# A change to a kernel

A Trainium2 kernel in raw Bass. Each change is traced through the code before it is run; then its result is given, and at the end why.

## The inputs

From the reference program:

~~~python
kernel_name = 'mk_prb_d1_jaxref_r8_747e66'
_drawn_inputs = setup_inputs
def setup_inputs(seed: int=0):
    np.random.seed(seed)
    _w = jnp.asarray
    def _L0_attn_setup():
        import jax, jax.numpy as jnp
        import numpy as np
        D_MODEL = 128
        NUM_HEADS = 16
        D_K = D_MODEL // NUM_HEADS
        BATCH, SEQ = (2, 256)
        key = jax.random.key(seed)
        k = jax.random.split(key, 5)
        std = np.sqrt(2.0 / (D_MODEL + D_MODEL)).astype(np.float32)
        return {'x': jax.random.normal(k[0], (BATCH, SEQ, D_MODEL), dtype=jnp.float32), 'WQ': jax.random.normal(k[1], (D_MODEL, D_MODEL), dtype=jnp.float32) * std, 'WK': jax.random.normal(k[2], (D_MODEL, D_MODEL), dtype=jnp.float32) * std, 'WV': jax.random.normal(k[3], (D_MODEL, D_MODEL), dtype=jnp.float32) * std, 'WO': jax.random.normal(k[4], (D_MODEL, D_MODEL), dtype=jnp.float32) * std}
    _L0_attn_in = _L0_attn_setup()
    def _L0_ffn_setup():
        import jax, jax.numpy as jnp
        import numpy as np
        FEATURES = 128
        D_IN = 128
        def fp8_gemm_optimized(x, input_scale, kernel, kernel_scale):
            s_in = input_scale[0]
            s_k = kernel_scale[0]
            x_q = (x.astype(jnp.float32) / s_in).astype(jnp.float8_e4m3fn)
            k_q = (kernel.astype(jnp.float32) / s_k).astype(jnp.float8_e4m3fn)
            y = jnp.dot(x_q.astype(jnp.float32), k_q.astype(jnp.float32), preferred_element_type=jnp.float32)
            return y * (s_in * s_k)
        key = jax.random.key(seed)
        kx, kk, kb = jax.random.split(key, 3)
        x = jax.random.normal(kx, (4, 1024, D_IN), dtype=jnp.float32)
        limit = np.sqrt(6.0 / (D_IN + FEATURES)).astype(np.float32)
        kernel = jax.random.uniform(kk, (D_IN, FEATURES), dtype=jnp.float32, minval=-limit, maxval=limit).astype(jnp.bfloat16)
        input_scale = jnp.ones((1,), dtype=jnp.float32)
        kernel_scale = jnp.ones((1,), dtype=jnp.float32)
        bias = jnp.zeros((FEATURES,), dtype=jnp.bfloat16)
        return {'x': x, 'kernel': kernel, 'input_scale': input_scale, 'kernel_scale': kernel_scale, 'bias': bias}
    _L0_ffn_in = _L0_ffn_setup()
    _d = {'L0_attn_x': _L0_attn_in['x'], 'L0_attn_WQ': _L0_attn_in['WQ'], 'L0_attn_WK': _L0_attn_in['WK'], 'L0_attn_WV': _L0_attn_in['WV'], 'L0_attn_WO': _L0_attn_in['WO'], 'L0_ffn_kernel': _L0_ffn_in['kernel'], 'L0_ffn_input_scale': _L0_ffn_in['input_scale'], 'L0_ffn_kernel_scale': _L0_ffn_in['kernel_scale'], 'L0_ffn_bias': _L0_ffn_in['bias']}
    _x0 = _d['L0_attn_x']
    _d['L0_attn_x'] = jax.random.normal(jax.random.fold_in(jax.random.key(seed), 1), (2, 1024, 128), dtype=_x0.dtype)
    del _x0
    return _d
def setup_inputs(seed=0):
    import zlib
    import numpy as np
    out = dict(_drawn_inputs(seed))
    spreads = {'L0_ffn_bias': (0.0, 0.1)}
    factors = {}
    for name, (base, spread) in spreads.items():
        noise = np.random.default_rng([zlib.crc32(name.encode()), seed]).standard_normal(out[name].shape)
        drawn = base * np.exp(spread * noise) if base else spread * noise
        out[name] = jnp.asarray(drawn.astype(out[name].dtype))
    for name, factor in factors.items():
        out[name] = (out[name] * factor).astype(out[name].dtype)
    return out
~~~

## The kernel

This version passes the check below. Parts that the changes do not touch are left out, as marked.

~~~python
import concourse.bass as bass
from concourse import mybir
from contextlib import ExitStack
fp32 = mybir.dt.float32
bf16 = mybir.dt.bfloat16
fp8 = mybir.dt.float8e4
u32 = mybir.dt.uint32
ALU = mybir.AluOpType
ACT = mybir.ActivationFunctionType
AX = mybir.AxisListType
B, S, D = 2, 1024, 128
H = 16
DK = D // H
J = 4
GB = H // J
NG = B * GB
T = S // 128
C = 512
NC = S // C
TC = C // 128
NP = 3
SPLIT_ROWS = NP * NP * DK
PAD_ROWS = 96
MAX_ROWS = PAD_ROWS + NP
VW = 32
MASKED = -3.0e38
EPS = 1e-5
SCALE = float(DK) ** -0.5
BF16_ONES = 1.0019378662109375
FP8_TOP = 240.0
OVERFLOW = 7.3e35
P_RING = 6
FX = B * S // NG
FIRST = 4
A_FIRST = 2
S_RING = 2
A_RING = 3
UNUSED = A_RING + 1
def score_steps():
    steps = []
    for c in range(NC):
# ... lines 42 to 49 left out
        steps.append((c, [(256 * j, j, first + 2, 256, 256, True) for j in range(J)]))
    return steps
def max_units():
    units = []
    for pair in (0, 2):
        for j in (pair, pair + 1):
            units.append((0, [(0, j, 3, 0, 4, True, None)]))
        for j in (pair, pair + 1):
            units.append((0, [(0, j, 2, 0, 3, True, None), (384, j, 0, 0, 1, True, None)]))
        units.append((0, [(256 * n, pair + n, 1, 0, 2, True, None) for n in range(2)]))
    for pair in (0, 2):
        for j in (pair, pair + 1):
            for i in range(4, 8):
                units.append((1, [(0, j, i, 0, 4, False, 0)]))
            units.append((1, [(0, j, 7, 4, 4, True, 1)]))
            units.append((1, [(0, j, 6, 4, 3, True, 1), (384, j, 4, 4, 1, True, 1)]))
        units.append((1, [(256 * n, pair + n, 5, 4, 2, True, 1) for n in range(2)]))
    return units
STEPS = score_steps()
MASKED_STEPS = [n for n, (_, pieces) in enumerate(STEPS) if pieces[0][5]]
NSTEP = len(STEPS)
UNITS = max_units()
N0 = sum(c == 0 for c, _ in UNITS)
TURN = "turn"
RING = UNITS[:N0 + 4] + [(TURN, 0)] + [*UNITS[N0 + 4:], (TURN, 1)]
RING_ADD = -len(RING) % A_RING
NR = len(RING) + RING_ADD
Q0_FREE = sum(c == 0 for c, _ in STEPS)
K0_FREE = Q0_FREE + 2 * TC
VALUES = {}
_s = 0
while _s < NSTEP:
    _n = 1 if _s + 1 == NSTEP or STEPS[_s + 1][0] != STEPS[_s][0] else 2
    VALUES[_s + _n - 1 + 2] = list(range(_s, _s + _n))
    _s += _n
O0_DONE = Q0_FREE - 1 + 2
def values_place(place):
    return place if place < NSTEP + 2 else place - NSTEP
def value_pieces(place):
    return sorted(((step, p) for step in VALUES.get(place, []) for p in STEPS[step][1]),
                  key=lambda e: (e[1][2], e[0], e[1][1]))
def spread_units():
    spots, at = [], 0
    for place in range(A_FIRST, NSTEP + A_FIRST):
        at += sum(piece[4] for piece in STEPS[place % NSTEP][1])
        spots.append((at, (place, 0)))
        for m, (_, piece) in enumerate(value_pieces(values_place(place))):
            at += piece[4] * PV_COST
            spots.append((at, (place, m + 1)))
    need = [TURN_COST if unit[0] == TURN else sum(128 * p[4] + 64 for p in unit[1]) for unit in RING]
    where, spent = {}, 0
    for n in range(len(RING)):
        due = at * SPAN * spent / sum(need)
        where.setdefault(min(spot for spot in spots if spot[0] >= due)[1], []).append(n)
        spent += need[n]
    return where
PV_COST = 1.25
TURN_COST = 800
SPAN = 1.0
SPREAD = spread_units()
def attention_kernel(nc, x, wq, wk, wv, wo, wf, s_in, s_k, bias, out):
    ctx = ExitStack()
    with ctx:
        def sb(name, shape, dt):
            return ctx.enter_context(nc.sbuf_tensor(name, shape, dt))
        def sem(name):
            return ctx.enter_context(nc.semaphore(name))
        parts_dram = nc.dram_tensor("parts_dram", (2, NC, NG, DK, NP, J, C), bf16, kind="Internal").ap()
        raw_dram = nc.dram_tensor("raw_dram", (NG, 128, S), fp32, kind="Internal").ap()
# ... lines 119 to 122 left out
        std = sb("std", [128, B * T], fp32)
        rstd = sb("rstd", [128, B * T], fp32)
        eps = sb("eps", [128, 1], fp32)
        w_sb = sb("w_sb", [128, 4, D], fp32)
        w_qk = sb("w_qk", [128, 2, D], fp32)
        wf_sb = sb("wf_sb", [128, D], bf16)
        bias_sb = sb("bias_sb", [128, D], bf16)
        scales = sb("scales", [128, 2], fp32)
        inverse = sb("inverse", [128, 2], fp32)
        half_inverse = sb("half_inverse", [128, 2], fp32)
        scale_both = sb("scale_both", [128, 1], fp32)
        identf = sb("identf", [128, 128], fp32)
        mask_qk = sb("mask_qk", [128, C], bf16)
        xnT = sb("xnT", [128, B * S], fp32)
        parts = sb("parts", [128, 2, NP, B * S], bf16)
        rest = sb("rest", [128, 2, C], fp32)
        qk1 = sb("qk1", [128, 2, S], fp32)
        v_all = sb("v_all", [128, NG, T, 32], fp32)
        xq = sb("xq", [128, B * S], bf16)
        kq = sb("kq", [128, D], bf16)
        f_x = sb("f_x", [128, FX], bf16)
        f_a = sb("f_a", [128, FX], fp32)
        f_b = sb("f_b", [128, FX], fp32)
        f_c = sb("f_c", [128, FX], fp32)
        f8_big = sb("f8_big", [128, FX], fp8)
        f8_small = sb("f8_small", [128, FX], fp8)
        qr = sb("qr", [128, 2, NC, J, C], bf16)
        kr = sb("kr", [128, 2, NC, J, C], bf16)
        vr = sb("vr", [128, 2, T, J, VW], fp32)
        probs = sb("probs", [128, P_RING, 2 * C], fp32)
        part_min = sb("part_min", [128, J * TC, 2], fp32)
        unused = sb("unused", [128, UNUSED, 2, C], bf16)
        neg_max = sb("neg_max", [128, NC, J * TC], fp32)
        max_rest = sb("max_rest", [J * TC, 128], fp32)
        max_parts = sb("max_parts", [J * TC, NC, NP, 128], bf16)
        raw_sb = sb("raw_sb", [128, NC, C], fp32)
        att = sb("att", [128, NC * B, C], fp32)
        sums = sb("sums", [128, NC * B, C], fp32)
        y_sb = sb("y_sb", [128, NC * B, TC, D], bf16)
        ffn = sb("ffn", [128, B * T, D], bf16)
        y_out = sb("y_out", [128, NC * B, TC, D], fp32)
        ps = ctx.enter_context(nc.psum_tensor("ps", [128, 8, C], fp32))
        ps_scores = ps[:, 0:4, :].rearrange("p (s b) c -> p s (b c)", s=S_RING)
        ps_max = ps[:, 4:7, :]
        ps_out = ps[:, 7, :]
        x_loaded = [sem(f"x_loaded{n}") for n in range(B * NC)]
        w_loaded = sem("w_loaded")
        f_loaded = sem("f_loaded")
        w_turned = sem("w_turned")
        consts_zero = sem("consts_zero")
        consts = sem("consts")
        rows_set = sem("rows_set")
        norm = sem("norm")
        std_ready = sem("std_ready")
        eps_set = sem("eps_set")
        xn_ready = sem("xn_ready")
        turned = sem("turned")
# ... lines 180 to 196 left out
        probs_ready = sem("probs_ready")
        probs_masked = sem("probs_masked")
        mask_begun = sem("mask_begun")
        max_begun = sem("max_begun")
        probs_free = sem("probs_free")
        out_ready = sem("out_ready")
        out_free = sem("out_free")
        raw_stored = [sem(f"raw_stored{c}") for c in range(NC)]
        bank_ready = sem("bank_ready")
        bank_free = sem("bank_free")
        max_ready = sem("max_ready")
        max_chain = sem("max_chain")
        max_split = sem("max_split")
        max_rows = [sem(f"max_rows{c}") for c in range(NC)]
        factors_ready = sem("factors_ready")
        quantised = sem("quantised")
        ffn_ready = sem("ffn_ready")
        ffn_scaled = sem("ffn_scaled")
        ffn_done = sem("ffn_done")
        att_loaded = [sem(f"att_loaded{n}") for n in range(NC * B)]
        att_ready = sem("att_ready")
        fin_chain = sem("fin_chain")
        y_ready = sem("y_ready")
        y_used = sem("y_used")
        y_out_ready = sem("y_out_ready")
        out_stored = sem("out_stored")
        block = ctx.enter_context(nc.Block())
        x_tiles = x.rearrange("b (t p) d -> b p t d", p=128)
        out_tiles = out.rearrange("b (t p) d -> b p t d", p=128)
        NLOOP = (NG - 2) // 2
        def store_part(eng, t, b, c, p, done):
            eng.dma_start(parts_dram[t, c, b * GB:(b + 1) * GB, :, p, :, :].rearrange("g d j t -> (g d) j t"),
                          parts[:, t, p, b * S + c * C:b * S + (c + 1) * C]).then_inc(done, 16)
        @block.sync
        def _(sp):
            for n in range(B * NC):
                sp.dma_start(xs[:, n * TC:(n + 1) * TC, :], x_tiles[n // NC][:, (n % NC) * TC:(n % NC + 1) * TC, :]
                             ).then_inc(x_loaded[n], 16)
                if n == 0:
                    for m, w in enumerate((wq, wk, wv)):
                        sp.dma_start(w_sb[:, m, :], w).then_inc(w_loaded, 16)
            for n, w in enumerate((s_in, s_k)):
                sp.dma_start(scales[:, n:n + 1], w.rearrange("(a n) -> a n", a=1).broadcast_to([128, 1])).then_inc(f_loaded, 16)
# ... lines 240 to 242 left out
            def load_rows(G, s, c, what):
                for r in range(NP):
                    o = NP * DK * r
                    if "q" in what:
                        sp.dma_start(qr[o:o + NP * DK, s, c, :, :],
                                     parts_dram[0, c, G].rearrange("d p j t -> (d p) j t")).then_inc(rows_loaded[s][c], 16)
                    if "k" in what:
                        sp.dma_start(kr[o:o + NP * DK, s, c, :, :].rearrange("a j t -> a (j t)"),
                                     parts_dram[1, c, G, :, r].rearrange("d j t -> d (j t)").unsqueeze(1)
                                     .broadcast_to([DK, NP, J * C])).then_inc(rows_loaded[s][c], 16)
            def store_raw(G, c, done):
                sp.wait_ge(out_free, done + 1)
                sp.dma_start(raw_dram[G, :, c * C:(c + 1) * C], raw_sb[:, c, :]).then_inc(raw_stored[c], 16)
            def store_max_rows(G, s, c):
                sp.wait_ge(max_split, NC * G + c + 1)
                for p in range(NP):
                    sp.dma_start(qr[PAD_ROWS + p:PAD_ROWS + p + 1, s, c, :, :].rearrange("a j t -> a (j t)"),
                                 max_parts[:, c, p, :]).then_inc(max_rows[c], 16)
            def group(G, s, loads, maxima):
                if loads:
                    sp.wait_ge(scores_ready, NSTEP * G + Q0_FREE)
                    load_rows(G + 2, s, 0, "q")
                store_raw(G, 0, NC * G + 1)
                if maxima:
                    store_max_rows(G + 1, 1 - s, 0)
                if loads:
                    sp.wait_ge(scores_ready, NSTEP * G + K0_FREE)
                    load_rows(G + 2, s, 0, "k")
                if loads:
                    sp.wait_ge(scores_ready, NSTEP * (G + 1))
                    load_rows(G + 2, s, 1, "qk")
                store_raw(G, 1, NC * G + 2)
                if maxima:
                    store_max_rows(G + 1, 1 - s, 1)
            for t in range(2):
                for p in range(NP):
                    sp.wait_ge(part_ready, NP * t + p + 1)
                    store_part(sp, t, 0, 0, p, stored[0])
            sp.wait_ge(rows_set, 2)
            for c in range(NC):
                sp.wait_ge(stored[c], 16 * 2 * NP)
                load_rows(0, 0, c, "qk")
            store_max_rows(0, 0, 0)
            for c in range(NC):
                load_rows(1, 1, c, "qk")
            for t in range(2):
                for p in range(NP):
                    if p < 2:
                        sp.wait_ge((qk1_ready, middle_ready)[p], (2 * (NC - 1) + t + 1, t + 1)[p])
                    else:
                        sp.wait_ge(low_ready, t + 1)
                    for c in range(NC):
                        store_part(sp, t, 1, c, p, row1_stored)
            store_max_rows(0, 0, 1)
            sp.wait_ge(row1_stored, 16 * 2 * NP * NC)
            with sp.Fori(0, NLOOP) as it:
                for s in range(2):
                    group(2 * it + s, s, True, True)
            group(NG - 2, 0, False, True)
            def load_att(b, c):
                src = raw_dram[b * GB:(b + 1) * GB, :, c * C:(c + 1) * C].rearrange("g (j r) t -> (g j) r t", j=J)
                n = b * NC + c
                sp.dma_start(att[:, n, :], src[:, 0:DK, :]).then_inc(att_loaded[n], 16)
                sp.dma_start(sums[:, n, :], src[:, DK:2 * DK, :]).then_inc(att_loaded[n], 16)
# ... lines 307 to 312 left out
            def store_out(n):
                sp.wait_ge(y_out_ready, n + 1)
                b, c = divmod(n, NC)
                sp.dma_start(out_tiles[b, :, c * TC:(c + 1) * TC, :], y_out[:, n, :, :]).then_inc(out_stored, 16)
# ... lines 317 to 321 left out
            store_out(2)
            store_out(3)
            sp.wait_ge(out_stored, 16 * NC * B)
        @block.gpsimd
        def _(pool):
            pool.memset(identf[:], 0.0).then_inc(consts_zero, 1)
            pool.memset(mask_qk[:], 0.0).then_inc(consts_zero, 1)
            pool.wait_ge(consts_zero, 2)
            pool.affine_select(out=identf[:], in_=identf[:], compare_op=ALU.not_equal, fill=1.0, base=0,
                               pattern=[[-1, 128]], channel_multiplier=1).then_inc(consts, 1)
            pool.affine_select(out=mask_qk[:, C - 128:], in_=mask_qk[:, C - 128:], compare_op=ALU.is_ge, fill=MASKED,
                               base=0, pattern=[[-1, 128]], channel_multiplier=1).then_inc(consts, 1)
            pool.wait_ge(consts, 2)
            pool.memset(kr[64:128].rearrange("p s c j t -> p (s c j t)").bitcast(fp32), BF16_ONES).then_inc(rows_set, 1)
            pool.wait_ge(rows_set, 1)
            pool.memset(qr[64:PAD_ROWS].rearrange("p s c j t -> p (s c j t)").bitcast(u32), 0).then_inc(rows_set, 1)
            pool.wait_ge(rows_set, 2)
            pool.memset(vr[:], 1.0).then_inc(rows_set, 1)
            def quantise(src, dst, n):
                w = src.shape[1]
                pool.tensor_scalar(f_a[:, 0:w], src, half_inverse[:, n:n + 1], FP8_TOP, ALU.mult, ALU.min)
                pool.drain()
                pool.tensor_scalar(f_a[:, 0:w], f_a[:, 0:w], -FP8_TOP, None, ALU.max)
                pool.drain()
                pool.tensor_copy(f8_big[:, 0:w], f_a[:, 0:w], saturate=False)
                pool.drain()
                pool.tensor_copy(f_c[:, 0:w], f8_big[:, 0:w])
                pool.drain()
                pool.tensor_scalar(f_b[:, 0:w], f_c[:, 0:w], -0.5, 0.5, ALU.max, ALU.min)
                pool.drain()
                pool.tensor_tensor(f_c[:, 0:w], f_c[:, 0:w], f_b[:, 0:w], ALU.subtract)
                pool.drain()
                pool.tensor_scalar(f_c[:, 0:w], f_c[:, 0:w], 2.0, None, ALU.mult)
                pool.drain()
                pool.tensor_scalar(f_a[:, 0:w], src, inverse[:, n:n + 1], 1.0, ALU.mult, ALU.min)
                pool.drain()
                pool.tensor_scalar(f_a[:, 0:w], f_a[:, 0:w], -1.0, None, ALU.max)
# ... lines 359 to 364 left out
                pool.drain()
                return pool.tensor_tensor(dst, f_c[:, 0:w], f_a[:, 0:w], ALU.add)
            for t in range(2):
                for p in range(NP):
                    pool.wait_ge(part_ready, NC * NP + NP * t + p + 1)
                    store_part(pool, t, 0, 1, p, stored[1])
            pool.wait_ge(f_loaded, 16 * 5)
            pool.wait_ge(factors_ready, 3)
            quantise(wf_sb[:], kq[:], 1)
            for t in range(2):
                pool.wait_ge(qk1_ready, 2 * (NC - 1) + t + 1)
                pool.tensor_tensor(qk1[:, t, :], qk1[:, t, :], parts[:, t, 0, S:2 * S], ALU.subtract).then_inc(rest1_ready, 1)
            for t in range(2):
                pool.wait_ge(middle_ready, t + 1)
                pool.tensor_tensor(parts[:, t, 2, S:2 * S], qk1[:, t, :], parts[:, t, 1, S:2 * S], ALU.subtract
                                   ).then_inc(low_ready, 1)
            def mask_probs(G, step):
                c, pieces = STEPS[step]
                blocks = probs[:, step % P_RING, :]
                if len(pieces) == 2:
                    views = [blocks.rearrange("p (a b) -> p a b", a=2)[:, :, 0:128]]
                elif pieces[1][0] == 384:
                    views = [half.rearrange("p (a b) -> p a b", b=128)[:, 0:4:3, :] for half in (blocks[:, 0:C], blocks[:, C:2 * C])]
                else:
                    views = [blocks.rearrange("p (a b) -> p a b", a=4)[:, :, 0:128]]
                pool.wait_ge(probs_ready, NSTEP * G + step + 1)
                pool.sem_inc(mask_begun, 1)
                for view in views:
                    last = pool.affine_select(out=view, in_=view, compare_op=ALU.is_ge, fill=0.0, base=0,
                                              pattern=[[0, view.shape[1]], [1, 128]], channel_multiplier=-1)
                last.then_inc(probs_masked, 1)
            def quantise_share(n):
                pool.tensor_copy(f_x[:], xnT[:, bass.ts(n, FX)])
                pool.drain()
                return quantise(f_x[:], xq[:, bass.ts(n, FX)], 0)
            def add_bias(n):
                pool.wait_ge(ffn_scaled, n + 1)
                pool.tensor_tensor(ffn[:, n * TC:(n + 1) * TC, :], y_sb[:, n, :, :],
                                   bias_sb[:, :].unsqueeze(1).broadcast_to([128, TC, D]), ALU.add).then_inc(ffn_done, 1)
            def group(G, final_share=False, last=False):
                for step in MASKED_STEPS:
                    if step >= FIRST:
                        mask_probs(G, step)
                    if step == Q0_FREE - 1:
                        if not last:
                            done = quantise_share(G + 1)
                            if final_share:
                                done.then_inc(quantised, 1)
                        else:
                            for n in range(B * NC):
                                add_bias(n)
                if not last:
                    for step in range(FIRST):
                        mask_probs(G + 1, step)
# ... lines 419 to 428 left out
        def _(act):
            def take_std(n):
                act.wait_ge(norm, n + 1)
                act.activation(std[:, n * TC:(n + 1) * TC], moments[:, n * TC:(n + 1) * TC, 1], ACT.Sqrt,
                               bias=eps[:, 0:1]).then_inc(std_ready, 1)
            def take_xnT(n):
                act.wait_ge(turned, n + 1)
                act.activation(xnT[:, n * C:(n + 1) * C], ps[:, TURN_BANKS[n], :], ACT.Copy).then_inc(xnT_ready, 1)
            def take_qk(n):
                for t, ready in enumerate((q_ready, k_ready)):
                    bank = ps[:, PREP_BANKS[n][t], :]
                    act.wait_ge(ready, n + 1)
                    hi = act.activation(parts[:, t, 0, n * C:(n + 1) * C], bank, ACT.Copy)
                    if n < NC:
                        hi.then_inc(hi_ready, 1)
                    else:
                        act.activation(qk1[:, t, (n - NC) * C:(n - NC + 1) * C], bank, ACT.Copy).then_inc(qk1_ready, 1)
            def take_v(n):
                b, c = divmod(n, NC)
                act.wait_ge(v_ready, n + 1)
                act.activation(v_all[:, b * GB:(b + 1) * GB, c * TC:(c + 1) * TC, :],
                               ps[:, PREP_BANKS[n][2], :].rearrange("p (t g e) -> p g t e", t=TC, g=GB), ACT.Copy
                               ).then_inc(v_copied, 1)
            act.wait_ge(eps_set, 1)
            take_std(0)
            act.wait_ge(w_loaded, 48)
# ... lines 455 to 474 left out
            def exp_step(G, n, step):
                act.wait_ge(scores_ready, n + 1)
                act.wait_ge(probs_free, n + 1)
                act.activation(probs[:, step % P_RING, :], ps_scores[:, step % S_RING, :], ACT.Exp,
                               scale=SCALE).then_inc(probs_ready, 1)
            def copy_v(G, s):
                act.activation(vr[:, s, :, :, 0:DK],
                               v_all[:, G, :, :].rearrange("p t (j d) -> p t j d", j=J), ACT.Copy).then_inc(v_slot_ready, 1)
            def copy_out(G, c):
                act.wait_ge(out_ready, NC * G + c + 1)
                act.sem_inc(probs_free, 1)
                act.wait_ge(raw_stored[c], 16 * (G + 1))
                act.activation(raw_sb[:, c, :], ps_out, ACT.Copy).then_inc(out_free, 1)
            def group(G, s, last=False):
                for step in range(FIRST, NSTEP):
                    exp_step(G, NSTEP * G + step, step)
                    if step == 4 and not last:
                        act.wait_ge(probs_free, NSTEP * G + P_RING)
                        copy_v(G + 1, 1 - s)
                    if step == O0_DONE:
                        copy_out(G, 0)
                if not last:
                    for step in range(FIRST):
                        exp_step(G, NSTEP * (G + 1) + step, step)
                        if step == 1:
                            copy_out(G, 1)
            act.wait_ge(v_copied, 2)
            act.wait_ge(rows_set, 3)
            copy_v(0, 0)
            act.sem_inc(probs_free, P_RING)
            act.sem_inc(out_free, 1)
            act.sem_inc(raw_stored[0], 16)
            act.sem_inc(raw_stored[1], 16)
            for step in range(FIRST):
                exp_step(0, step, step)
# ... lines 510 to 515 left out
            copy_out(NG - 1, 0)
            for step in range(7, NSTEP):
                exp_step(NG - 1, NSTEP * (NG - 1) + step, step)
                n = step - 7
                if n < B * NC:
                    act.wait_ge(ffn_ready, n + 1)
                    act.activation(y_sb[:, n, :, :], ps_max[:, 0, :].rearrange("p (t d) -> p t d", d=D),
                                   ACT.Copy, scale=scale_both[:, 0:1]).then_inc(ffn_scaled, 1)
            copy_out(NG - 1, 1)
        @block.vector
        def _(dve):
            dve.memset(eps[:], EPS).then_inc(eps_set, 1)
            chain = 0
            def link(ins):
                nonlocal chain
                chain += 1
                ins.then_inc(prep_chain, 1)
                dve.wait_ge(prep_chain, chain)
            def layer_norm(n):
                dve.wait_ge(x_loaded[n], 16)
                tiles = range(n * TC, (n + 1) * TC)
                for t in tiles:
                    last = dve.bn_stats(stats[:, t, :], xs[:, t, :])
                link(last)
                for t in tiles:
                    last = dve.bn_aggr(moments[:, t, :], stats[:, t, :])
                last.then_inc(norm, 1)
                dve.wait_ge(std_ready, n + 1)
                link(dve.reciprocal(rstd[:, n * TC:(n + 1) * TC], std[:, n * TC:(n + 1) * TC]))
                for t in tiles:
                    dve.tensor_scalar(xn[:, t, :], xs[:, t, :], moments[:, t, 0:1], rstd[:, t:t + 1],
                                      ALU.subtract, ALU.mult).then_inc(xn_ready, 1)
            def split(c):
                for t in range(2):
                    bank = PREP_BANKS[c][t]
                    cols = slice(c * C, (c + 1) * C)
                    done = NC * NP * c + NP * t
                    dve.wait_ge(hi_ready, 2 * c + t + 1)
                    dve.tensor_tensor(rest[:, t, :], ps[:, bank, :], parts[:, t, 0, cols], ALU.subtract).then_inc(part_ready, 1)
                    dve.wait_ge(part_ready, done + 1)
                    dve.tensor_copy(parts[:, t, 1, cols], rest[:, t, :]).then_inc(part_ready, 1)
                    dve.wait_ge(part_ready, done + 2)
                    dve.tensor_tensor(parts[:, t, 2, cols], rest[:, t, :], parts[:, t, 1, cols], ALU.subtract).then_inc(part_ready, 1)
                    dve.wait_ge(part_ready, done + 3)
            layer_norm(0)
            layer_norm(1)
            split(0)
            dve.wait_ge(f_loaded, 16 * 5)
            dve.reciprocal(inverse[:], scales[:]).then_inc(factors_ready, 1)
            dve.wait_ge(factors_ready, 1)
            dve.tensor_scalar(half_inverse[:], inverse[:], 0.5, None, ALU.mult).then_inc(factors_ready, 1)
            dve.tensor_tensor(scale_both[:], scales[:, 0:1], scales[:, 1:2], ALU.mult).then_inc(factors_ready, 1)
            split(1)
            CHAIN = 2 * 4 + 1
            def maxima(G, before=None):
                links = 0
                def linked(ins):
                    nonlocal links
                    links += 1
                    ins.then_inc(max_chain, 1)
                    dve.wait_ge(max_chain, CHAIN * G + links)
                for n, unit in enumerate(RING):
                    if before:
                        before(n)
                    dve.wait_ge(bank_ready, NR * G + n + 1)
                    if unit[0] != TURN and unit[1][0][5]:
                        dve.sem_inc(max_begun, 1)
                    bank = ps_max[:, n % A_RING, :]
                    if unit[0] == TURN:
                        c = unit[1]
                        rows = bank[0:J * TC, 0:128]
                        if not (isinstance(G, int) and G == 0):
                            dve.wait_ge(max_rows[c], 16 * NP * G)
                        to = [max_parts[:, c, p, :] for p in range(NP)]
                        linked(dve.tensor_copy(to[0], rows))
                        ins = dve.tensor_tensor(max_rest[:], rows, to[0], ALU.subtract)
                        linked(ins)
                        dve.sem_inc(bank_free, 1 + (RING_ADD if n == len(RING) - 1 else 0))
                        linked(dve.tensor_copy(to[1], max_rest[:]))
                        linked(dve.tensor_tensor(to[2], max_rest[:], to[1], ALU.subtract))
                        dve.sem_inc(max_split, 1)
                        continue
                    for k, (col, j, i, _, blocks, diag, part) in enumerate(unit[1]):
                        src = bank[:, col:col + 128 * blocks]
                        at = j * TC + i % TC
                        to = neg_max[:, 0, at:at + 1] if part is None else part_min[:, at, part:part + 1]
                        if diag:
                            last = dve.tensor_tensor_reduce(
                                out=unused[:, n % UNUSED, k, 0:128 * blocks], in0=src,
                                in1=mask_qk[:, C - 128 * blocks:], scale=-1.0, scalar=-MASKED, op0=ALU.add,
                                op1=ALU.min, accum_out=to)
                        else:
                            last = dve.tensor_reduce(to, src, AX.X, ALU.max, negate=True)
                    last.then_inc(bank_free, 1)
                    if n == N0 - 1:
                        dve.wait_ge(bank_free, NR * G + n + 1 + A_RING)
                        dve.sem_inc(max_ready, 1)
                    if n == len(RING) - 2:
                        dve.wait_ge(bank_free, NR * G + n + 1 + A_RING)
                        linked(dve.tensor_reduce(neg_max[:, 1, :], part_min[:], AX.X, ALU.min))
                        dve.sem_inc(max_ready, 1)
            dve.sem_inc(bank_free, A_RING)
            maxima(0, lambda n: n in LATE_NORMS and layer_norm(NC + LATE_NORMS.index(n)))
            with dve.Fori(0, NLOOP) as it:
                for s in range(2):
                    maxima(2 * it + s + 1)
            maxima(NG - 1)
            fin = 0
            def fin_link(ins):
                nonlocal fin
                fin += 1
                ins.then_inc(fin_chain, 1)
                dve.wait_ge(fin_chain, fin)
            def finish_att(n):
                dve.wait_ge(att_loaded[n], 32)
                fin_link(dve.reciprocal(sums[:, n, :], sums[:, n, :]))
                dve.tensor_tensor(att[:, n, :], att[:, n, :], sums[:, n, :], ALU.mult).then_inc(att_ready, 1)
            def finish_out(n):
                dve.wait_ge(y_ready, n + 1)
                tiles = slice(n * TC, (n + 1) * TC)
                ins = dve.tensor_tensor(y_out[:, n, :, :], ps_max[:, 1 + n % 2, :].rearrange("p (t d) -> p t d", d=D),
                                        xs[:, tiles, :], ALU.add)
                ins.then_inc(y_used, 1)
                dve.wait_ge(y_used, n + 1)
                dve.wait_ge(ffn_done, n + 1)
                dve.tensor_tensor(y_out[:, n, :, :], y_out[:, n, :, :], ffn[:, tiles, :], ALU.add).then_inc(y_out_ready, 1)
# ... lines 642 to 650 left out
        def _(pe):
            pe.wait_ge(consts, 1)
            pe.wait_ge(w_loaded, 48)
            def turn_x(n):
                for i in range(TC):
                    pe.wait_ge(xn_ready, n * TC + i + 1)
                    last = pe.transpose(ps[:, TURN_BANKS[n], i * 128:(i + 1) * 128], xn[:, n * TC + i, :], identf[:])
                last.then_inc(turned, 1)
            def project_in(n):
                bq, bk, bv = PREP_BANKS[n]
                pe.wait_ge(xnT_ready, n + 1)
                moving = xnT[:, n * C:(n + 1) * C]
                pe.matmul(ps[:, bq, :], w_qk[:, 0, :], moving, start=True, stop=True).then_inc(q_ready, 1)
                pe.matmul(ps[:, bk, :], w_qk[:, 1, :], moving, start=True, stop=True).then_inc(k_ready, 1)
                if n >= NC:
                    pe.wait_ge(v_copied, n)
                for i in range(TC):
                    last = pe.matmul(ps[:, bv, i * 128:(i + 1) * 128], xnT[:, (n * TC + i) * 128:(n * TC + i + 1) * 128],
                                     w_sb[:, 2, :], start=True, stop=True)
                last.then_inc(v_ready, 1)
            turn_x(0)
            pe.wait_ge(w_turned, 2)
            project_in(0)
            turn_x(1)
            project_in(1)
            def ring_unit(G, s, n):
                unit = RING[n]
                bank = ps_max[:, n % A_RING, :]
                if unit[0] == TURN:
                    c = unit[1]
                    pe.wait_ge(max_ready, NC * G + c + 1)
                    pe.wait_ge(bank_free, NR * G + n + 1)
                    pe.transpose(bank[0:J * TC, 0:128], neg_max[:, c, :], identf[:]).then_inc(
                        bank_ready, 1 + (RING_ADD if n == len(RING) - 1 else 0))
                    return
                c, pieces = unit
                pe.wait_ge(bank_free, NR * G + n + 1)
                for col, j, i, k0, nk, _, _ in pieces:
                    width = nk * 128
                    q0 = (i % TC) * 128
                    last = pe.matmul(bank[:, col:col + width], qr[0:PAD_ROWS, s, i // TC, j, q0:q0 + 128],
                                     kr[0:PAD_ROWS, s, k0 // TC, j, (k0 % TC) * 128:(k0 % TC) * 128 + width],
                                     start=True, stop=True)
                last.then_inc(bank_ready, 1)
            def pass_a(G, s, turn, ns):
                for n in ns:
                    if n == 0:
                        pe.wait_ge(rows_loaded[s][0], 16 * 2 * NP * (turn + 1))
                    if n == N0:
                        pe.wait_ge(rows_loaded[s][1], 16 * 2 * NP * (turn + 1))
                    ring_unit(G, s, n)
            def scores(G, s, n, step):
                c, pieces = STEPS[step]
                if step == 0 or step == Q0_FREE:
                    pe.wait_ge(max_rows[c], 16 * NP * (G + 1))
                if not (isinstance(n, int) and n < S_RING):
                    pe.wait_ge(probs_ready, n + 1 - S_RING)
                for col, j, kb, q0, width, _ in pieces:
                    to = ps_scores[:, step % S_RING, :]
                    last = pe.matmul(to[:, col:col + width],
                                     kr[0:MAX_ROWS, s, kb // TC, j, (kb % TC) * 128:(kb % TC) * 128 + 128],
                                     qr[0:MAX_ROWS, s, c, j, q0:q0 + width], start=True, stop=True)
                last.then_inc(scores_ready, 1)
            def values(G, s, place, between):
                steps = VALUES.get(place)
                if steps is None:
                    between(0)
                    return
                c = STEPS[steps[0]][0]
                between(0)
# ... lines 721 to 724 left out
                if steps[-1] in MASKED_STEPS:
                    pe.wait_ge(probs_masked, len(MASKED_STEPS) * G + MASKED_STEPS.index(steps[-1]) + 1)
                else:
                    pe.wait_ge(probs_ready, NSTEP * G + steps[-1] + 1)
                todo = value_pieces(place)
                for m, (step, (col, j, kb, q0, width, _)) in enumerate(todo):
                    ins = pe.matmul(ps_out[32 * j:32 * j + 32, q0:q0 + width], vr[:, s, kb, j, :],
                                    probs[:, step % P_RING, col:col + width], start=(kb == 0), stop=(kb == TC * c + 2),
                                    skip_group_check=True)
                    if m == len(todo) - 1:
                        if steps[-1] in (Q0_FREE - 1, NSTEP - 1):
                            ins.then_inc(out_ready, 1)
                        else:
                            ins.then_inc(probs_free, len(steps))
                    between(m + 1)
            def group(G, s, turn, following=True, after_next=True, extra=None):
                for place in range(FIRST, NSTEP + FIRST):
                    if place < NSTEP:
                        scores(G, s, NSTEP * G + place, place)
                    elif following:
                        scores(G + 1, 1 - s, NSTEP * (G + 1) + place - NSTEP, place - NSTEP)
                    elif place >= NSTEP + 2:
                        break
                    def between(m):
                        if place < NSTEP + A_FIRST:
                            if following:
                                pass_a(G + 1, 1 - s, turn + s, SPREAD.get((place, m), []))
                        elif after_next:
                            pass_a(G + 2, s, turn + 1, SPREAD.get((place - NSTEP, m), []))
                    if place < NSTEP + 2:
                        values(G, s, place, between)
                    else:
                        values(G + 1, 1 - s, place - NSTEP, between)
                    if extra:
                        extra(place)
            pe.wait_ge(v_copied, 1)
            pe.wait_ge(part_ready, 2 * NP)
            turn_x(2)
            pass_a(0, 0, 0, range(A_PARTS[0]))
            turn_x(3)
            pe.wait_ge(v_copied, NC)
            pe.wait_ge(part_ready, 2 * NC * NP)
            project_in(2)
            pass_a(0, 0, 0, range(A_PARTS[0], A_PARTS[1]))
# ... lines 769 to 772 left out
            for place in range(FIRST):
                scores(0, 0, place, place)
                if place < A_FIRST:
                    begin, end = (AHEAD + (len(RING) - AHEAD) * n // A_FIRST for n in (place, place + 1))
                    pass_a(0, 0, 0, range(begin, end))
                values(0, 0, place, lambda m: place >= A_FIRST and pass_a(1, 1, 0, SPREAD.get((place, m), [])))
# ... lines 779 to 782 left out
            def dense(n):
                if n == 0:
                    pe.wait_ge(bank_free, NR * NG + A_RING)
                    pe.wait_ge(quantised, 1)
                else:
                    pe.wait_ge(ffn_scaled, n)
                for i in range(TC):
                    t = n * TC + i
                    last = pe.matmul(ps_max[:, 0, i * 128:(i + 1) * 128], xq[:, t * 128:(t + 1) * 128], kq[:],
                                     start=True, stop=True)
                last.then_inc(ffn_ready, 1)
            def project(n):
                pe.wait_ge(att_ready, n + 1)
                if n >= 2:
                    pe.wait_ge(y_used, n - 1)
                if n == 0:
                    pe.wait_ge(f_loaded, 16 * 5)
                for i in range(TC):
                    last = pe.matmul(ps_max[:, 1 + n % 2, i * 128:(i + 1) * 128], att[:, n, i * 128:(i + 1) * 128],
                                     w_sb[:, 3, :], start=True, stop=True)
                last.then_inc(y_ready, 1)
            def last_group_extra(place):
                if 7 <= place < 7 + B * NC:
                    dense(place - 7)
                if place == 11:
                    project(0)
                if place == 13:
                    project(1)
# ... lines 811 to 813 left out
LATE_NORMS = [0, 3]
A_PARTS = [4, 8]
AHEAD = 20
PREP_BANKS = [(4, 5, 6), (7, 0, 1), (0, 1, 2), (3, 7, 2)]
TURN_BANKS = [0, 1, 2, 3]
_INS = ['L0_attn_x', 'L0_attn_WQ', 'L0_attn_WK', 'L0_attn_WV', 'L0_attn_WO', 'L0_ffn_kernel',
        'L0_ffn_input_scale', 'L0_ffn_kernel_scale', 'L0_ffn_bias']
def kernel(**inputs):
# ... lines 822 to 827 left out
    for name in _INS:
        a = _np.ascontiguousarray(inputs[name])
        arrays[f"in_{name}"] = a
        args.append(nc.dram_tensor(f"in_{name}", a.shape, _mybir.dt.from_np(a.dtype), kind="ExternalInput").ap())
    out = nc.dram_tensor("out", (B, S, D), fp32, kind="ExternalOutput").ap()
# ... lines 833 to 836 left out
~~~

## The check

Each version is built for the chip and then run in the instruction-level simulator with its race detector on. The run must end, and the outputs must be finite and agree with the reference within bounds. A version can fail by a data race, a semaphore race, a deadlock, NaN or inf, wrong values, a read of memory that it has not written, or a refusal by the build. The simulator fills memory that was never written with NaN and refuses most reads of bytes that still belong to an earlier tile.

## Change 1, to the kernel above

~~~diff
--- before.py
+++ after.py
@@ -71,7 +71,8 @@
 UNITS = max_units()
 N0 = sum(c == 0 for c, _ in UNITS)
 TURN = "turn"
-RING = UNITS[:N0 + 4] + [(TURN, 0)] + [*UNITS[N0 + 4:], (TURN, 1)]
+TURN_AFTER = NP + 3
+RING = UNITS[:N0 + TURN_AFTER] + [(TURN, 0)] + [*UNITS[N0 + TURN_AFTER:], (TURN, 1)]
 RING_ADD = -len(RING) % A_RING
 NR = len(RING) + RING_ADD
 Q0_FREE = sum(c == 0 for c, _ in STEPS)
@@ -132,6 +133,7 @@
         half_inverse = sb("half_inverse", [128, 2], fp32)
         scale_both = sb("scale_both", [128, 1], fp32)
         identf = sb("identf", [128, 128], fp32)
+        ident = sb("ident", [128, 128], bf16)
         mask_qk = sb("mask_qk", [128, C], bf16)
         xnT = sb("xnT", [128, B * S], fp32)
         parts = sb("parts", [128, 2, NP, B * S], bf16)
@@ -153,8 +155,9 @@
         part_min = sb("part_min", [128, J * TC, 2], fp32)
         unused = sb("unused", [128, UNUSED, 2, C], bf16)
         neg_max = sb("neg_max", [128, NC, J * TC], fp32)
-        max_rest = sb("max_rest", [J * TC, 128], fp32)
-        max_parts = sb("max_parts", [J * TC, NC, NP, 128], bf16)
+        max_rest = sb("max_rest", [128, NC, J * TC], fp32)
+        max_parts = sb("max_parts", [128, NC, 128], bf16)
+        max_turned = sb("max_turned", [NP * J * TC, NC, 128], bf16)
         raw_sb = sb("raw_sb", [128, NC, C], fp32)
         att = sb("att", [128, NC * B, C], fp32)
         sums = sb("sums", [128, NC * B, C], fp32)
@@ -206,7 +209,6 @@
         bank_free = sem("bank_free")
         max_ready = sem("max_ready")
         max_chain = sem("max_chain")
-        max_split = sem("max_split")
         max_rows = [sem(f"max_rows{c}") for c in range(NC)]
         factors_ready = sem("factors_ready")
         quantised = sem("quantised")
@@ -224,6 +226,8 @@
         x_tiles = x.rearrange("b (t p) d -> b p t d", p=128)
         out_tiles = out.rearrange("b (t p) d -> b p t d", p=128)
         NLOOP = (NG - 2) // 2
+        def turned_view(bank):
+            return bank[:, 0:64].bitcast(bf16)
         def store_part(eng, t, b, c, p, done):
             eng.dma_start(parts_dram[t, c, b * GB:(b + 1) * GB, :, p, :, :].rearrange("g d j t -> (g d) j t"),
                           parts[:, t, p, b * S + c * C:b * S + (c + 1) * C]).then_inc(done, 16)
@@ -254,10 +258,9 @@
                 sp.wait_ge(out_free, done + 1)
                 sp.dma_start(raw_dram[G, :, c * C:(c + 1) * C], raw_sb[:, c, :]).then_inc(raw_stored[c], 16)
             def store_max_rows(G, s, c):
-                sp.wait_ge(max_split, NC * G + c + 1)
-                for p in range(NP):
-                    sp.dma_start(qr[PAD_ROWS + p:PAD_ROWS + p + 1, s, c, :, :].rearrange("a j t -> a (j t)"),
-                                 max_parts[:, c, p, :]).then_inc(max_rows[c], 16)
+                sp.wait_ge(bank_free, A_RING + NR * G + (RING.index((TURN, 0)) + 1 if c == 0 else NR))
+                sp.dma_start(qr[PAD_ROWS:PAD_ROWS + NP, s, c, :, :].rearrange("p j t -> p (j t)"),
+                             max_turned[:, c, :]).then_inc(max_rows[c], 16)
             def group(G, s, loads, maxima):
                 if loads:
                     sp.wait_ge(scores_ready, NSTEP * G + Q0_FREE)
@@ -331,7 +334,9 @@
                                pattern=[[-1, 128]], channel_multiplier=1).then_inc(consts, 1)
             pool.affine_select(out=mask_qk[:, C - 128:], in_=mask_qk[:, C - 128:], compare_op=ALU.is_ge, fill=MASKED,
                                base=0, pattern=[[-1, 128]], channel_multiplier=1).then_inc(consts, 1)
-            pool.wait_ge(consts, 2)
+            pool.wait_ge(consts, 1)
+            pool.tensor_copy(ident[:], identf[:]).then_inc(consts, 1)
+            pool.wait_ge(consts, 3)
             pool.memset(kr[64:128].rearrange("p s c j t -> p (s c j t)").bitcast(fp32), BF16_ONES).then_inc(rows_set, 1)
             pool.wait_ge(rows_set, 1)
             pool.memset(qr[64:PAD_ROWS].rearrange("p s c j t -> p (s c j t)").bitcast(u32), 0).then_inc(rows_set, 1)
@@ -525,6 +530,7 @@
         @block.vector
         def _(dve):
             dve.memset(eps[:], EPS).then_inc(eps_set, 1)
+            dve.memset(max_parts[:], 0.0).then_inc(eps_set, 1)
             chain = 0
             def link(ins):
                 nonlocal chain
@@ -566,14 +572,22 @@
             dve.tensor_scalar(half_inverse[:], inverse[:], 0.5, None, ALU.mult).then_inc(factors_ready, 1)
             dve.tensor_tensor(scale_both[:], scales[:, 0:1], scales[:, 1:2], ALU.mult).then_inc(factors_ready, 1)
             split(1)
-            CHAIN = 2 * 4 + 1
+            CHAIN = NC * NP + 1
             def maxima(G, before=None):
-                links = 0
-                def linked(ins):
-                    nonlocal links
-                    links += 1
-                    ins.then_inc(max_chain, 1)
-                    dve.wait_ge(max_chain, CHAIN * G + links)
+                def split_max(c, k):
+                    parts_at = [max_parts[:, c, p * J * TC:(p + 1) * J * TC] for p in range(NP)]
+                    if not (c or k):
+                        dve.wait_ge(eps_set, 2)
+                    else:
+                        dve.wait_ge(max_chain, CHAIN * G + (NP + 1) * c + k)
+                    if k == 0:
+                        dve.tensor_copy(parts_at[0], neg_max[:, c, :]).then_inc(max_chain, 1)
+                    elif k == 1:
+                        dve.tensor_tensor(max_rest[:, c, :], neg_max[:, c, :], parts_at[0], ALU.subtract).then_inc(max_chain, 1)
+                    elif k == 2:
+                        dve.tensor_copy(parts_at[1], max_rest[:, c, :]).then_inc(max_chain, 1)
+                    else:
+                        dve.tensor_tensor(parts_at[2], max_rest[:, c, :], parts_at[1], ALU.subtract).then_inc(max_ready, 1)
                 for n, unit in enumerate(RING):
                     if before:
                         before(n)
@@ -583,17 +597,10 @@
                     bank = ps_max[:, n % A_RING, :]
                     if unit[0] == TURN:
                         c = unit[1]
-                        rows = bank[0:J * TC, 0:128]
                         if not (isinstance(G, int) and G == 0):
-                            dve.wait_ge(max_rows[c], 16 * NP * G)
-                        to = [max_parts[:, c, p, :] for p in range(NP)]
-                        linked(dve.tensor_copy(to[0], rows))
-                        ins = dve.tensor_tensor(max_rest[:], rows, to[0], ALU.subtract)
-                        linked(ins)
-                        dve.sem_inc(bank_free, 1 + (RING_ADD if n == len(RING) - 1 else 0))
-                        linked(dve.tensor_copy(to[1], max_rest[:]))
-                        linked(dve.tensor_tensor(to[2], max_rest[:], to[1], ALU.subtract))
-                        dve.sem_inc(max_split, 1)
+                            dve.wait_ge(max_rows[c], 16 * G)
+                        dve.tensor_copy(max_turned[:, c, :], turned_view(bank)[0:NP * J * TC]).then_inc(
+                            bank_free, 1 + (RING_ADD if n == len(RING) - 1 else 0))
                         continue
                     for k, (col, j, i, _, blocks, diag, part) in enumerate(unit[1]):
                         src = bank[:, col:col + 128 * blocks]
@@ -607,13 +614,15 @@
                         else:
                             last = dve.tensor_reduce(to, src, AX.X, ALU.max, negate=True)
                     last.then_inc(bank_free, 1)
-                    if n == N0 - 1:
-                        dve.wait_ge(bank_free, NR * G + n + 1 + A_RING)
-                        dve.sem_inc(max_ready, 1)
+                    if N0 < n <= N0 + NP + 1:
+                        if n == N0 + 1:
+                            dve.wait_ge(bank_free, NR * G + N0 + A_RING)
+                        split_max(0, n - N0 - 1)
                     if n == len(RING) - 2:
                         dve.wait_ge(bank_free, NR * G + n + 1 + A_RING)
-                        linked(dve.tensor_reduce(neg_max[:, 1, :], part_min[:], AX.X, ALU.min))
-                        dve.sem_inc(max_ready, 1)
+                        dve.tensor_reduce(neg_max[:, 1, :], part_min[:], AX.X, ALU.min).then_inc(max_chain, 1)
+                        for k in range(NP + 1):
+                            split_max(1, k)
             dve.sem_inc(bank_free, A_RING)
             maxima(0, lambda n: n in LATE_NORMS and layer_norm(NC + LATE_NORMS.index(n)))
             with dve.Fori(0, NLOOP) as it:
@@ -680,7 +689,7 @@
                     c = unit[1]
                     pe.wait_ge(max_ready, NC * G + c + 1)
                     pe.wait_ge(bank_free, NR * G + n + 1)
-                    pe.transpose(bank[0:J * TC, 0:128], neg_max[:, c, :], identf[:]).then_inc(
+                    pe.transpose(turned_view(bank), max_parts[:, c, :], ident[:]).then_inc(
                         bank_ready, 1 + (RING_ADD if n == len(RING) - 1 else 0))
                     return
                 c, pieces = unit
@@ -702,7 +711,7 @@
             def scores(G, s, n, step):
                 c, pieces = STEPS[step]
                 if step == 0 or step == Q0_FREE:
-                    pe.wait_ge(max_rows[c], 16 * NP * (G + 1))
+                    pe.wait_ge(max_rows[c], 16 * (G + 1))
                 if not (isinstance(n, int) and n < S_RING):
                     pe.wait_ge(probs_ready, n + 1 - S_RING)
                 for col, j, kb, q0, width, _ in pieces:
~~~

### Trace

1. The hunks, in order.
- Ring: TURN for chunk 0 moves from N0+4 to N0+TURN_AFTER, with TURN_AFTER = 6.
- New SBUF `ident` bf16 [128,128]; `max_rest` becomes [128,2,16] fp32, `max_parts` [128,2,128] bf16, new `max_turned` [48,2,128] bf16.
- `max_split` goes; `turned_view` views 64 fp32 columns of a bank as 128 bf16.
- `store_max_rows`: one DMA of 48x128 into three rows of `qr`, waiting on `bank_free`.
- Pool: cast `identf` to `ident`, `consts` reaches 3.
- Vector: memset of `max_parts`; `split_max` on `max_chain`, `max_ready`, `eps_set`; the TURN is a copy; splits after units N0+1..N0+4 and at the end.
- PE: bf16 transpose of `max_parts`; `max_rows` target becomes 16*(G+1).

2. Ring numbers. The c=0 units per pair are 2+2+1 = 5, so N0 = 10. Per pair, c=1 has 2*(4+1+1)+1 = 13, so 26. `RING` has 36+2 = 38; RING_ADD = -38 mod 3 = 1; NR = 39. TURN 0 is at index 16, TURN 1 at 37. `RING_ADD` is added by PE and by vector at n = 37, so both counts keep 39 a group. AHEAD = 20 and A_PARTS are still legal split points; `SPREAD` is recomputed.

3. Where do the splits run? `N0 < n <= N0+NP+1` gives n = 11..14, k = 0..3, all before n = 16. None is the TURN, so the `continue` skips none. Before k = 0 stands `wait_ge(bank_free, NR*G + 10 + 3)`.

4. Does that wait cover `neg_max[:,0,:]`? Writers are units 0..9. `bank_free` starts at 3 and unit n brings it to 39G+3+n+1, so 39G+13 means unit 9 is done. Increments come from the one vector queue in order, and one count each, so 13 needs ten completions of the vector's own FIFO. After unit 11 the sum could be 13 only with unit 9 finished. It covers.

5. The chain counts. CHAIN = 2*3+1 = 7. Increments a group: c=0 k=0,1,2 gives 3; the `tensor_reduce` 1; c=1 k=0,1,2 gives 3; total 7. Waits: c=0,k=1: 7G+1; k=2: +2; k=3: +3. c=1,k=0: 7G+4+0, the reduce; k=1: +5; k=2: +6; k=3: +7. Each matches the preceding writer. For c=0,k=0 the wait is `eps_set` 2.

6. `eps_set`: two memsets on vector, each +1. Activation waits for `eps_set` >= 1 before it reads `eps`. Could the second increment meet it first? Both are on the vector queue, which is strict FIFO, so the first completes first; the same counter style is used by `part_ready`, and for `inverse` then `scale_both` in `factors_ready` 2 and 3. It holds.

7. `consts`: Pool's first affine_select gives 1, the mask select 2, the cast 3. PE waits `consts` >= 1 for `identf`, and the new `pool.wait_ge(consts, 1)` guards the cast's read of `identf`. The mask select is between; its increment follows the first in Pool order. The page says cores can run ahead, but an instruction's completion needs all eight, so the second's completion needs each core past the first. Does PE order `ident` before the first TURN? PE's wait is only 1. The first TURN needs `max_ready`, from vector's work on units 0..9, whose matmuls read `qr`/`kr` rows 64..95; these come after `rows_set`, which sp waits for (`rows_set, 2`) before `load_rows`, then `rows_loaded`, which PE waits on in `pass_a` at n=0. The memset that increments `rows_set` follows `pool.wait_ge(consts, 3)`. So `ident` is ordered through Pool, sp and PE. The same chain serves `mask_qk` on vector: `bank_ready` follows PE.

8. `max_ready`: k=3 increments on completion, once per c per group. PE waits 2G+c+1. The c=1 split ends after c=0's. Good. PE reads `max_parts[:,c,:]`, all 128 columns: 48 written, 80 zero by the memset, whose order with PE comes through `eps_set` 2 on vector and then `max_ready`. For c=1 the same vector wait is earlier.

9. Does the next group's split overwrite `max_parts[:,c]` while PE still reads? In group G+1, vector writes at n=11 after `bank_ready` for group G's TURN (same queue, n=16 and n=37 passed). For c=1 TURN 37 of G was waited before. `max_rest[:,c]`: its reader k=3 signals `max_ready`, not `max_chain`, and the next write is k=1 of G+1; vector is a FIFO, and between are TURN copies that waited on `bank_ready` from a transpose that waited on `max_ready`. Ordered. `neg_max[:,0]` is rewritten by unit 0 of G+1; readers k=0,1 of G signalled `max_chain` waited by k=3. Likewise `neg_max[:,1]`: k=0 and k=1 waited by k=2. `part_min` is read by the reduce, waited.

10. The reduce at n = 36 waits `bank_free` 39G+37+3 = unit 36 done. It writes `neg_max[:,1]` before PE's TURN 37. Does deadlock arise? PE's TURN 37 waits `max_ready` 2G+2, given by vector after unit 36, with no need of TURN 37. TURN 16 needs units up to 14; fine. With three banks, unit 17 and 18 behind it are not needed.

11. The transpose: `max_parts[:,c,:]` 128x128 bf16, identity bf16, output bf16 128 partitions x 128. The page says a transpose writes the input dtype uncast; even unit-step run, aligned: each element lands at its address. `ps_max` bank is 512 fp32 columns, `[:,0:64]` bitcast gives 128 bf16. It runs in a slot freed by `bank_free` 39G+n+1, meaning unit n-3 is done. The page says the transpose clears bits as `first_mm` does; later matmuls there use start=True. Group G's later units do not accumulate in `ps_max`.

12. Layout. Output row p*16 + (j*4+tile), column token. Rows 0..47 copied to `max_turned`. Source order in DMA: (p, j, tile, token) = 48*128 = 6144; destination three partitions x (j t) = 4*512 = 2048, total 6144. Orders agree. The old DMA already paired 16x128 with 1x2048; here dims 3x2048 against 48x128 have equal element count. The vector read starts at partition 0 with 48 partitions, bf16 PSUM read is allowed. Is the DMA shape mismatch accepted? The earlier form [1,2048] from [16,128] was a mismatch too; `att` loads also reshape sides. Destination partition steps are on dim 0. Nothing printed refuses it.

13. `store_max_rows` wait: c=0: 3+39G+16+1 = 39G+20. TURN 16 completes at 39G+3+17 = 39G+20. c=1: 3+39G+39 = 39(G+1)+3, TURN 37 with +2: 39G+3+37+2. Exact. For c=0, can another increment meet 39G+20? The single vector FIFO increments in order. The final increment of 2 goes from 39G+40 to 42, fine. After the last group, `dense` waits `NR*NG + 3`, met at the end.

14. Is a vector `sem_inc` racing `bank_free`? Initial `sem_inc(bank_free, A_RING)` remains and precedes the loop; the removed ones were in the TURN. Engine-attached and sequencer increments mix only at the start.

15. WAR on `max_turned`: vector waits `max_rows[c]` >= 16G before TURN of G, meaning DMA G-1 done. First G=0 skips. sp's DMA into `qr` rows 96..98 slot s: the former readers, scores of G-2 on that slot, must be done. In `group(G)`, `store_max_rows(G+1, 1-s, 0)` follows `store_raw(G,0)`, itself after group G-1's scores of chunk 0 and more. The order there is not altered except for the dropped `max_split` wait, replaced by a `bank_free` wait that comes at the same place.
 Prologue: sp waits for chunk 0 rows before `load_rows(1,1,...)`. TURN 0 of group 0 at index 16 needs units up to 15, c=1 units, whose rows are `rows_loaded[0][1]`, issued earlier by `load_rows(0,0,c)`. In PE's prologue, ring 16 falls after `A_PARTS[1]` = 8 and by `AHEAD` = 20 in left-out lines 769 to 772; `project_in(3)` likely sits there. The old TURN was at 14, also past 8 and under 20, so it is in the same interval.

16. The prologue uses banks 4..6 for `PREP_BANKS[0]`, and vector's ring begins after `split(1)`, unchanged. LATE_NORMS 0 and 3 precede. Steady deadlock: sp in `group(G)` blocks on TURN 0 of G+1 before `load_rows(G+2,"k")`; the ring of G+1 runs during places 2..; 16 instead of 14 of 38 slots shifts slightly. Do scores of G+1 (place NSTEP) wait on it? They need `max_rows`, and sp gets there after `scores_ready` Q0_FREE of G and `out_free`. No cycle: TURN 16 sits mid-group in `SPREAD`, and its matmuls need only rows of G+1 already loaded.

17. Precision: the negated maximum is split into bf16 pieces before the turn rather than after; bf16 transpose by identity is exact for them. The sums equal the same fp32 maximum. Unused rows 48..127 carry zeros and are not copied.

18. SBUF: `ident` 256 B, `max_rest` 128 against 512, `max_parts` 512 against 1536, `max_turned` 512. Growth: 1408 against 2048, a fall of 640 B. New operands: `identf` to `ident` on Pool is SBUF only. `max_parts` bf16 with fp32 `neg_max` in `tensor_tensor` are SBUF operands at partition 0.

19. Weighing: every new buffer has a writer ordered before its reader, and the counts 39, 7 and 16 close. The riskiest access is PE's read of `ident`, closed by `pool.wait_ge(consts, 3)` ahead of `rows_set`. Next is the bf16 view of PSUM with the reshaping DMA, which no printed line contradicts. The forecast is a pass.

Verdict before the run: it passes the check (chance of passing: 80 in 100).

### Result

The version passed the check.

## Why change 1 passed

A near version failed with a data race:

~~~text
RaceCondition: Single-core race (core 0)
READ(max_turned) without proper synchronization with prior op WRITE(max_turned) which is DVE instruction #115, but this READ is only synchronized with DVE instructions through #110. The current op is SDMA packets on HWDGE queue of SP (qSPDynamicHW) engines 0,1,2 (#30 on engine 0).
Prior Instruction I-1339 : DVE TensorCopy wait:S[bank_ready]>=17 out=[dt.bfloat16@max_turned_set:[[256, 48], [1, 128]]] in=[dt.bfloat16@ps_set+5120:[[8192, 48], [1, 128]]]  update:S[bank_free]++1
[cut]
~~~

From that version to this one (the hunks that bear on the fault; 5 others are left out):

~~~diff
--- before.py
+++ after.py
@@ -210,5 +210,4 @@
         max_ready = sem("max_ready")
         max_chain = sem("max_chain")
-        max_split = sem("max_split")
         max_rows = [sem(f"max_rows{c}") for c in range(NC)]
         factors_ready = sem("factors_ready")
@@ -260,5 +259,5 @@
                 sp.dma_start(raw_dram[G, :, c * C:(c + 1) * C], raw_sb[:, c, :]).then_inc(raw_stored[c], 16)
             def store_max_rows(G, s, c):
-                sp.wait_ge(max_split, NC * G + c + 1)
+                sp.wait_ge(bank_free, A_RING + NR * G + (RING.index((TURN, 0)) + 1 if c == 0 else NR))
                 sp.dma_start(qr[PAD_ROWS:PAD_ROWS + NP, s, c, :, :].rearrange("p j t -> p (j t)"),
                              max_turned[:, c, :]).then_inc(max_rows[c], 16)
@@ -598,7 +600,6 @@
                         if not (isinstance(G, int) and G == 0):
                             dve.wait_ge(max_rows[c], 16 * G)
-                        dve.tensor_copy(max_turned[:, c, :], turned_view(bank)).then_inc(
+                        dve.tensor_copy(max_turned[:, c, :], turned_view(bank)[0:NP * J * TC]).then_inc(
                             bank_free, 1 + (RING_ADD if n == len(RING) - 1 else 0))
-                        dve.sem_inc(max_split, 1)
                         continue
                     for k, (col, j, i, _, blocks, diag, part) in enumerate(unit[1]):
~~~

The change is most easily broken at the handoff from vector to the DMA of `max_turned`. The passing version keeps it right with two lines. The TURN copy carries its own `.then_inc(bank_free, ...)`, and `store_max_rows` waits for `A_RING + NR * G + (RING.index((TURN, 0)) + 1 if c == 0 else NR)`. With the TURN at index 16 and NR = 39, chunk 0 waits for 39G+20, which only the completed copy supplies. Chunk 1 waits for 39G+42, reached by the last TURN's increment of 2.

The near version kept `sp.wait_ge(max_split, NC * G + c + 1)`, raised by `dve.sem_inc(max_split, 1)` directly after that copy, with no wait between. The message names the copy, DVE #115 with `wait:S[bank_ready]>=17`, and an SP-queue read of `max_turned` synchronized only through #110. The Trainium skill's PSUM page states the deciding rule: a sequencer increment waits for dispatch, not completion, so the increment belongs on the producing instruction.

In the original kernel the same `sem_inc(max_split, 1)` was safe because `linked` waited on `max_chain` for the last split first.

The memset of `max_parts` and the full-width transpose are separate edits; no run shows what omitting them alone would do (not run).

On a chip. No chip run of this version is shown, and a pass in the simulator leaves that open.

The trace in hindsight. The forecast was right. Step 6 errs in its comparison, though not in its conclusion: `half_inverse`, not `inverse`, raises `factors_ready` to 2, and `split` waits for each `part_ready` increment before it issues the next, so that is not the same style. Step 13 decided it: it recounts 39G+20 and 39G+42 against the completions of TURN 16 and TURN 37. It did not say why `max_split` was dropped; step 15 only calls the new wait one that "comes at the same place", and step 19 ranks the read of `ident` as riskiest instead of the DMA's read of `max_turned`. The recounts in steps 2, 5 and 18 hold: 38 entries and NR 39, chain 7, 1408 against 2048 bytes. Step 15's "likely sits there" about `project_in(3)` and step 16's placement of TURN 16 rest partly on left-out lines. The pass settles the doubts of step 12 on the reshaping DMA and step 11 on the bf16 transpose for build and simulator only.

To carry over. When a change moves a DMA's producer or drops a wait after it, check that the semaphore the DMA waits on is incremented by the producing instruction itself, by a later compute instruction of its engine, or by an instruction (a `sem_inc` too) that follows a wait for its completion or an explicit drain of its engine; then recount that wait's value.
